# A change to a kernel

A Trainium2 kernel in raw Bass. Each change is traced through the code before it is run; then its result is given, and at the end why.

## The inputs

From the reference program:

~~~python
kernel_name = 'mk_early_fusion_d2_tok_img512_r4_1bf166'
~~~

The reference program's inputs, by name, type and shape:

~~~text
x: float32 [32, 3, 96, 96]
txt: float32 [32, 77, 128]
L0_tok_W_main: float32 [64, 768]
L0_tok_b_main: float32 [64]
L0_tok_W_sx: float32 [16, 768]
L0_tok_b_sx: float32 [16]
L0_tok_W_sy: float32 [16, 768]
L0_tok_b_sy: float32 [16]
L0_tok_ln_g: float32 [128]
L0_tok_ln_b: float32 [128]
L0_attn_qkv1_w: float32 [128, 384]
L0_attn_qkv2_w: float32 [128, 384]
L0_attn_proj_w: float32 [128, 128]
L0_attn_conv1_w: float32 [16, 6]
L0_attn_conv1_b: float32 [16]
L0_attn_conv2_w: float32 [4, 16]
L0_attn_conv2_b: float32 [4]
L0_attn_chain_logit: float32 []
L0_ffn_Wg: float32 [128, 8]
L0_ffn_W1: float32 [8, 128, 256]
L0_ffn_b1: float32 [8, 256]
L0_ffn_W2: float32 [8, 256, 128]
L0_ffn_b2: float32 [8, 128]
L1_attn_Wq: float32 [128, 128]
L1_attn_bq: float32 [128]
L1_attn_Wk: float32 [128, 128]
L1_attn_bk: float32 [128]
L1_attn_Wv: float32 [128, 128]
L1_attn_bv: float32 [128]
L1_attn_Wo: float32 [128, 128]
L1_attn_bo: float32 [128]
L1_attn_rel_k: float32 [137, 16]
L1_attn_rel_v: float32 [137, 16]
L1_ffn_router_w: float32 [128, 8]
L1_ffn_router_b: float32 [8]
L1_ffn_Wi: float32 [8, 128, 512]
L1_ffn_Wh: float32 [8, 128, 512]
L1_ffn_b: float32 [8, 512]
L1_ffn_Wo: float32 [8, 128, 128]
L1_ffn_bo: float32 [8, 128]
~~~

## The kernel

This version passes the check below. Parts that the changes do not touch are left out, as marked.

~~~python
from contextlib import ExitStack, contextmanager
import numpy as np
import concourse.bass as bass
from concourse import mybir
F32 = mybir.dt.float32
F16 = mybir.dt.float16
ALU = mybir.AluOpType
ACT = mybir.ActivationFunctionType
AX_X = mybir.AxisListType.X
B = 32
NT = 36
TX = 77
N = NT + TX
D = 128
H = 8
# ... lines 16 to 18 left out
HB = 4
# ... lines 20 to 22 left out
    def done(self, instruction):
        instruction.then_inc(self.sem, 1)
        self.n += 1
        self.engine.wait_ge(self.sem, self.base + self.n)
# ... lines 27 to 37 left out
    def sb(self, name, shape, dtype=F32):
        return self.ctx.enter_context(self.nc.sbuf_tensor(f"{self.name}_{name}", shape, dtype))
# ... lines 40 to 46 left out
def signal(engine, instruction, sem, count):
    instruction.then_inc(sem, 1)
    engine.wait_ge(sem, count)
# ... lines 50 to 69 left out
def norm_and_turn(nc, name, h, hT, ps, ident, eps, hn=None, gate=None, gate_in=None, gate_count=0):
    M, G, BY_ACT = 8, B // 8, 6
# ... lines 72 to 147 left out
def front(nc, h, hT, ps, ident, eps, dram, next_loads, w_chain, next_in):
    CW, M, G, PARTS = 14, 8, B // 8, 4
    COLS = M * NT
    with Phase(nc, "front") as ph:
        sb = ph.sb
# ... lines 153 to 165 left out
        with ph.block() as block:
# ... lines 167 to 185 left out
            def _(pe):
# ... lines 187 to 201 left out
                def turn_tokens(g):
                    pe.wait_ge(s["tokT_ready"], g + 1)
                    after(pe, s["tok_normed"], M * (g - 1))
                    for i in range(M):
                        tr = pe.transpose(ps[0:NT, 2 + 2 * (g % 2) + i // 4, i % 4 * D:(i % 4 + 1) * D],
                                          tokT[:, g % 2, i * NT:(i + 1) * NT], ident[:])
                    tr.then_inc(s["tok_turned"], 1)
                def turn_rows(g):
                    for half in range(2):
                        after(pe, s["hT_ready"], 2 * (g - 1) + half + 1)
                        for i in range(4 * half, 4 * half + 4):
                            pe.wait_ge(s["row_normed"], M * g + i + 1)
                            tr = pe.transpose(ps[:, 6 + half, i % 4 * N:(i % 4 + 1) * N], hn[:, g % 2, i, :], ident[0:N, 0:N])
# ... lines 215 to 318 left out
def logic_attention(nc, h, hT, ps, ident, eps, dram):
    W = H * N
    R, G, C = 16, 7, 6
    RING, SAVED = 8, 5
    UNITS, STEPS, PAIRS = 15, 8, 4
    HALF = HB * N
    PV, FIRST = N + DK, 6
    CA, CB, GA, X, Y = 0, 2, 4, 6, 7
    SCORED = (0, 2, 4, 6)
    maps = nc.dram_tensor("la_maps", (SAVED, N, C, W), F32, kind="Internal").ap()
    with Phase(nc, "la") as ph:
        sb = ph.sb
# ... lines 331 to 342 left out
        consts_in = ph.sem("consts_in")
# ... lines 344 to 346 left out
        P, PT = sb("P", [N, 2, 2, H, PV]), sb("PT", [N, 2, W])
# ... lines 348 to 354 left out
        T, ych, yT = sb("T", [N, D]), sb("ych", [128, 4, N]), sb("yT", [128, N])
        top, total, inv = sb("top", [N, 2, H]), sb("total", [N, 2 * H]), sb("inv", [N, 2 * H])
# ... lines 357 to 386 left out
        with ph.block() as block:
            @block.sync
            def _(sp):
                sp.wait_ge(s["zeroed"], 1)
                def maps_in(n, g):
                    at = G * n + g
# ... lines 393 to 478 left out
            def _(pe):
                def conv(c, g):
# ... lines 481 to 485 left out
                    for i in range(4 if g < G else 1):
# ... lines 487 to 492 left out
                        rows = slice(32 * i, 32 * i + 32)
# ... lines 494 to 510 left out
                def score(z, i, part):
# ... lines 512 to 522 left out
                    for t in range(2):
                        for bank in range(2):
                            j = 2 * part + bank
                            rows = slice(32 * j, 32 * j + 32)
# ... lines 527 to 530 left out
                def turn_softmax(f, i):
                    pe.wait_ge(s["P_ready"], 2 * f + i + 1)
                    after(pe, s["ln_ready"], 2 * f)
                    for hd in range(H):
                        tr = pe.transpose(ps[0:N, (CB, CA)[i] + hd // HB, col(hd % HB)], P[:, f % 2, i, hd, 0:N], ident[0:N, 0:N])
# ... lines 536 to 545 left out
                def left_product(f):
                    pe.wait_ge(s["PT2_out"], f + 1)
                    pe.wait_ge(s["V_ready"], f + 1)
                    for hd in range(H):
                        bank, at = (CA + hd // 3, hd % 3) if hd < FIRST else (X, hd - FIRST)
# ... lines 551 to 555 left out
                def turn_mix(e):
# ... lines 557 to 559 left out
                    for hd in range(H):
                        tr = pe.transpose(ps[0:N, GA + hd // HB, col(hd % HB)], mix[:, e % 2, col(hd)], ident[0:N, 0:N])
# ... lines 562 to 700 left out
            def _(dve):
# ... lines 702 to 725 left out
                def mixing(m, i):
                    A = mix[:, m % 2]
                    S1, S2, chain = S[:, m % 4, 0], S[:, m % 4, 1], Cr[:, m % 3]
                    if i == 1:
# ... lines 730 to 732 left out
                        done = dve.scalar_tensor_tensor(A, gate[:, 2], -0.5, gate[:, 0], ALU.mult, ALU.add)
                    elif i == 2:
                        dve.wait_ge(s["soft_ready"], m + 1)
                        done = dve.scalar_tensor_tensor(soft[:], gate[:, 1], 1.0, soft[:], ALU.add, ALU.mult)
                    elif i == 3:
                        done = dve.scalar_tensor_tensor(chain, gate[:, 3], 1.0, chain, ALU.add, ALU.mult)
                    elif i == 4:
                        dve.wait_ge(s["mix_step"], 5 * m + 3)
                        done = dve.scalar_tensor_tensor(A, A, 0.5, S2, ALU.add, ALU.mult)
                    elif i == 5:
                        dve.wait_ge(s["mix_step"], 5 * m + 4)
                        done = dve.scalar_tensor_tensor(A, S1, 2.0, A, ALU.mult, ALU.add)
                    done.then_inc(s["mix_step"], 1)
# ... lines 746 to 748 left out
                def mix_sum(m):
                    A = mix[:, m % 2]
# ... lines 751 to 753 left out
                    dve.tensor_reduce(mix_top[:], by_head(A), AX_X, ALU.max).then_inc(s["mix_top_step"], 1)
                def mix_shift(m):
                    A = by_head(mix[:, m % 2])
                    dve.wait_ge(s["mix_top_step"], 2 * m + 2)
                    dve.tensor_tensor(A, A, per_head(mix_top[:]), ALU.subtract).then_inc(s["mixed"], 1)
# ... lines 759 to 770 left out
                def mix_total_of(m):
# ... lines 772 to 774 left out
                    dve.reciprocal(mix_inv[:], mix_total[:]).then_inc(s["E_inv"], 1)
# ... lines 776 to 809 left out
                dve.wait_ge(consts_in, ALL_IN)
# ... lines 811 to 851 left out
def expert_choice(nc, h, hT, ps, ident, eps, dram):
    E, F, TOP, PLACES = 8, 256, 2 * N // 8, 32
    HALF, Q = B // 2, 4
    GROUPS = HALF // Q
    with Phase(nc, "ec") as ph:
        sb = ph.sb
# ... lines 858 to 862 left out
        consts_in, gate_in = ph.sem("consts_in"), ph.sem("gate_in")
        with ph.block() as block:
            @block.sync
            def _(sp):
                sp.dma_start(w_gate[:], dram["ec_w_gate"]).then_inc(gate_in, 16)
                sp.dma_start(place_no[:], dram["ec_place_no"].partition_broadcast(N)).then_inc(consts_in, 16)
                sp.dma_start(b1[:], dram["ec_b1"]).then_inc(consts_in, 16)
                sp.dma_start(w1[:], dram["ec_w1"]).then_inc(consts_in, 16)
                sp.dma_start(w2[:], dram["ec_w2"]).then_inc(consts_in, 16)
                sp.dma_start(b2[:].rearrange("p e d -> p (e d)"), dram["ec_b2"].partition_broadcast(128)).then_inc(consts_in, 16)
# ... lines 873 to 875 left out
        rows = sb("rows", [128, 2, N])
        left, best = sb("left", [128, 2, N]), sb("best", [128, 2, 4, 8])
# ... lines 878 to 887 left out
        wide = [N, B, E]
        def images(q):
            return slice(Q * q, Q * q + Q)
        with ph.block() as block:
            @block.tensor
            def _(pe):
                def gather(q):
                    pe.wait_ge(s["hot_ready"], q + 1)
# ... lines 896 to 900 left out
                def turn(q):
                    pe.wait_ge(s["weighted_ready"], q + 1)
                    after(pe, s["back_ready"], q)
                    for e in range(E):
                        tr = pe.transpose(ps[:, 2 + e // HB, e % HB * N:(e % HB + 1) * N],
                                          weighted[:, q % 2, e].rearrange("p i s -> p (i s)"), ident[0:N, 0:N])
                    tr.then_inc(s["turned"], 1)
# ... lines 908 to 915 left out
                def second(n):
                    pe.wait_ge(s["hid_ready"], 2 * n + 2)
                    after(pe, s["out_ready"], n - 1)
                    for g in range(GROUPS):
                        for c in range(2):
                            mm = pe.matmul(ps[:, 6 + n % 2, g * D:(g + 1) * D], hid[:, n % 2, c, images(g)].rearrange("p i s -> p (i s)"),
                                           w2[:, n % E, c, :], start=(c == 0), stop=(c == 1))
                    mm.then_inc(s["out_made"], 1)
# ... lines 924 to 936 left out
                pe.wait_ge(consts_in, 80)
                pe.wait_ge(s["gate_ready"], 1)
                for k in range(2):
                    tr = pe.transpose(ps[:, 1, k * N:(k + 1) * N], gate[:, k * HALF:(k + 1) * HALF, :].rearrange("p b e -> p (b e)"),
                                      ident[0:N, 0:N])
                tr.then_inc(s["rows_made"], 1)
                for k in range(2):
                    pe.wait_ge(s["chosen"], k + 1)
                    pe.transpose(ps[0:N, 6 + k, 0:128], rank[:, k, :], ident[:]).then_inc(s["turned_back"], 1)
# ... lines 946 to 962 left out
            def _(act):
# ... lines 964 to 975 left out
                act.activation(gate[:], gate[:], ACT.Exp).then_inc(s["raised"], 1)
# ... lines 977 to 984 left out
            def _(dve):
                steps = Steps(dve, s["dve_step"])
                def one_hot(q):
# ... lines 988 to 997 left out
                def take_back(q):
                    dve.wait_ge(s["turned"], q + 1)
                    dve.tensor_copy(back[:, q].rearrange("p (k e) n -> p k (e n)", k=2), ps[:, 2:4, 0:HB * N]).then_inc(s["back_ready"], 1)
                def take_result(n):
                    k, e = n // E, n % E
                    dve.wait_ge(s["out_made"], n + 1)
                    dve.tensor_tensor(result[:, GROUPS * k:GROUPS * (k + 1), e, :], ps[:, 6 + n % 2, :].rearrange("p (g d) -> p g d", d=D),
                                      b2[:, e, :].unsqueeze(1).broadcast_to([128, GROUPS, D]), ALU.add).then_inc(s["out_ready"], 1)
# ... lines 1006 to 1014 left out
                dve.tensor_tensor(gate[:].rearrange("p (k i) e -> p k i e", i=4), scores,
                                  by_bank.unsqueeze(3).broadcast_to([N, B // 4, 4, E]), ALU.subtract).then_inc(s["shifted"], 1)
# ... lines 1017 to 1023 left out
                for k in range(2):
# ... lines 1025 to 1038 left out
                    dve.tensor_tensor(rank[:, k, :], rank[:, k, :], above[:, k, :], ALU.mult).then_inc(s["chosen"], 1)
# ... lines 1040 to 1059 left out
def relative_attention(nc, h, hT, ps, ident, eps, dram):
# ... lines 1061 to 1066 left out
    HALVES = ((0, 16), (16, G4))
    Q4 = 4
    SETS = 3
    with Phase(nc, "ra") as ph:
        sb = ph.sb
# ... lines 1072 to 1077 left out
        rows = [(b_v, "ra_b_v"), (b_out, "ra_b_out")]
        ALL_IN = 16 * (len(loads) + len(rows))
        consts_in = ph.sem("consts_in")
        with ph.block() as block:
            @block.sync
            def _(sp):
                for tile, name in loads:
                    sp.dma_start(tile[:], dram[name]).then_inc(consts_in, 16)
                for tile, name in rows:
                    sp.dma_start(tile[:], dram[name].partition_broadcast(N)).then_inc(consts_in, 16)
# ... lines 1088 to 1092 left out
        top, total, inv = sb("top", [N, 2, H]), sb("total", [N, 2, H]), sb("inv", [N, 2, H])
# ... lines 1094 to 1099 left out
        pick = q_room[:, SEL_AT:SEL_AT + H * D].rearrange("p (h c) -> p h c", h=H)
# ... lines 1101 to 1112 left out
        with ph.block() as block:
            @block.sync
            def _(sp):
# ... lines 1116 to 1118 left out
                sp.dma_start(pick, dram["ra_pick"]).then_inc(s["tables_in"], 16)
            @block.gpsimd
            def _(pool):
                pool.wait_ge(consts_in, ALL_IN)
                pool.wait_ge(s["bias_set"], 1)
                pool.tensor_tensor(h[:], h[:], b_out[:].unsqueeze(1).broadcast_to([N, B, D]), ALU.add).then_inc(s["bias_added"], 1)
                for b in range(B):
                    pool.wait_ge(s["inv_ready"], b + 1)
                    zb = by_head(z[:, b % 4])
                    pool.tensor_tensor(zb, zb, inv[:, b % 2].unsqueeze(2).broadcast_to([N, H, N]), ALU.mult).then_inc(s["normed"], 1)
            @block.tensor
            def _(pe):
# ... lines 1131 to 1168 left out
                def turn(b):
                    pe.wait_ge(s["normed"], b + 1)
                    if b:
                        pe.wait_ge(s["weights_ready"], b)
                    for hd in range(H):
                        part, bank, t = hd // 4, hd // 2 % 2, hd % 2
                        place_of = 4 * bank + 2 * part + t
                        tr = pe.transpose(ps[0:N, 6 + hd // HB, hd % HB * N:(hd % HB + 1) * N],
                                          z[:, b % 4, place_of * N:(place_of + 1) * N], ident[0:N, 0:N])
                    tr.then_inc(s["turned"], 1)
                def far_values(v):
                    if v >= 4:
                        pe.wait_ge(s["y2_dve"] if v % 2 else s["y2_act"], (v - 4) // 2 + 1)
                    for g in range(2 * v, min(2 * v + 2, G4)):
                        for r in range(4):
                            at = 4 * g + r
# ... lines 1185 to 1188 left out
                def place(c):
                    lo, hi = HALVES[c]
# ... lines 1191 to 1220 left out
                pe.wait_ge(consts_in, ALL_IN)
# ... lines 1222 to 1257 left out
            def far_values_out(v):
                n = len(range(2 * v, min(2 * v + 2, G4)))
                lo = 2 * v % 16
                return y2[:, lo:lo + n, :], ps[:, v % 4, 0:n * 256].rearrange("p (g x) -> p g x", g=n)
            def placed(c, r):
                lo, hi = HALVES[c]
                at = range(4 * lo + r, min(4 * hi, N), 4)
                return y2T[:, at[0]:at[-1] + 1:4, :], ps[:, 4 + r, 0:len(at) * B].rearrange("p (g b) -> p g b", b=B)
            @block.scalar
            def _(act):
                act.wait_ge(consts_in, ALL_IN)
# ... lines 1269 to 1275 left out
                for u in range(CHUNKS):
                    act.wait_ge(s["far_made"], u + 1)
                    act.activation(*far_out(u, 0), ACT.Copy).then_inc(s["far_act"], 1)
                for b in range(B):
# ... lines 1280 to 1282 left out
                    if b >= 4:
                        act.wait_ge(s["turned"], b - 3)
                    for place_of in range(H):
                        bank, at = place_of // HB, place_of % HB * N
                        a = act.activation(z[:, b % 4, place_of * N:(place_of + 1) * N],
                                           ps[0:N, 2 * (b % SETS) + bank, at:at + N], ACT.Exp,
                                           bias=top[:, b % 2, place_of:place_of + 1],
                                           accum_out=total[:, b % 2, place_of:place_of + 1])
                    a.then_inc(s["raised"], 1)
                for v in range(0, 15, 2):
                    if v == 8:
                        act.wait_ge(s["pick_made"], 1)
                        for r in range(2):
                            a = act.activation(*placed(0, r), ACT.Copy)
                        a.then_inc(s["pick_act"], 1)
                    act.wait_ge(s["y2_made"], v + 1)
                    act.activation(*far_values_out(v), ACT.Copy).then_inc(s["y2_act"], 1)
                act.wait_ge(s["pick_made"], 2)
                for r in range(2):
                    a = act.activation(*placed(1, r), ACT.Copy)
                a.then_inc(s["pick_act"], 1)
            @block.vector
            def _(dve):
                def largest(b):
# ... lines 1307 to 1309 left out
                    dve.tensor_reduce(top[:, b % 2].rearrange("p (k s) -> p k s", k=2), x, AX_X, ALU.max, negate=True)\
                       .then_inc(s["top_ready"], 1)
                def invert(b):
                    dve.wait_ge(s["raised"], b + 1)
                    after(dve, s["normed"], b - 1)
                    dve.reciprocal(inv[:, b % 2], total[:, b % 2]).then_inc(s["inv_ready"], 1)
                def weights_out(b):
                    dve.wait_ge(s["turned"], b + 1)
                    dve.tensor_copy(weights[:, :, b, :].rearrange("k (c h) n -> k c h n", c=2),
                                    ps[0:N, 6:8, 0:HB * N].rearrange("p c (h n) -> p c h n", h=HB)).then_inc(s["weights_ready"], 1)
                def near_out(c):
# ... lines 1321 to 1327 left out
                    signal(dve, dve.scalar_tensor_tensor(y, x[0], half_mask[:, 0:1], far, ALU.mult, ALU.add), s["yT_half"], c + 1)
# ... lines 1329 to 1334 left out
                dve.wait_ge(consts_in, ALL_IN)
                dve.tensor_scalar(q_bias[:], q_scale[:], b_q[:], None, ALU.mult).then_inc(s["bias_set"], 1)
                for c in range(B // Q4):
# ... lines 1338 to 1340 left out
                    dve.tensor_tensor(V[:, Q4 * c:Q4 * c + Q4, :], ps[0:N, bank + 2, :].rearrange("p (b d) -> p b d", d=D),
                                      b_v[:].unsqueeze(1).broadcast_to([N, Q4, D]), ALU.add).then_inc(s["kv_ready"], 1)
# ... lines 1343 to 1345 left out
                for b in range(B + 3):
# ... lines 1347 to 1350 left out
                    if b >= 3:
                        weights_out(b - 3)
# ... lines 1353 to 1367 left out
                    if c + 1 < B // Q4:
                        near_out(c + 1)
                    add(c)
def lstm_experts(nc, h, hT, ps, ident, eps, dram, out):
    E, K, T = 8, 2, B
    C = K * N
# ... lines 1374 to 1379 stand in the diff
    with Phase(nc, "ls") as ph:
        sb = ph.sb
        w_in, w_rec = sb("w_in", [D, E, 4, D]), sb("w_rec", [D, E, 4, D])
        w_route, b_route, order = sb("w_route", [D, E]), sb("b_route", [N, E]), sb("order", [N, E])
        w_in_loaded, w_rec_loaded, route_in = ph.sem("w_in_loaded"), ph.sem("w_rec_loaded"), ph.sem("route_in")
        with ph.block() as block:
            @block.sync
            def _(sp):
                sp.dma_start(w_route[:], dram["ls_w_route"]).then_inc(route_in, 16)
                sp.dma_start(b_route[:], dram["ls_b_route"].partition_broadcast(N)).then_inc(route_in, 16)
                sp.dma_start(order[:], dram["ls_order"].partition_broadcast(N)).then_inc(route_in, 16)
                sp.dma_start(w_in[:], dram["ls_w_in"]).then_inc(w_in_loaded, 16)
                sp.dma_start(w_rec[:], dram["ls_w_rec"]).then_inc(w_rec_loaded, 16)
# ... lines 1393 to 1401 stand in the diff
        w_row = sb("w_row", [E * K, 2, N])
        w_in_parts, w_rec_parts = sb("w_in_parts", [D, 2, E, 4, D], F16), sb("w_rec_parts", [D, 2, E, 4, D], F16)
        hT_parts = sb("hT_parts", [D, T, 2, NP], F16)
        xm = sb("xm", [D, 2, E, K, 2, NP], F16)
        gates = sb("gates", [D, 2, 3, 2 * C])
        cells = sb("cells", [D, P, 2, 2 * C])
        prod = sb("prod", [D, 2, 2 * C])
# ... lines 1409 to 1431 stand in the diff
                                 m_dram[t * E * K:(t + 1) * E * K, :].rearrange("r n -> (r n)").partition_broadcast(D)
                                 ).then_inc(choices_in[k], 16)
# ... lines 1434 to 1439 stand in the diff
                    sp.dma_start(w_all[:, k].rearrange("p e c -> p (e c)"),
                                 w_dram[rows, :].rearrange("r n -> (r n)").partition_broadcast(D)).then_inc(weights_in[k], 16)
                    sp.dma_start(w_row[:, k], w_dram[rows, :]).then_inc(weights_in[k], 16)
                def result(t):
# ... lines 1444 to 1451 stand in the diff
                masks(2)
                for t in range(2, T):
                    if t + 1 < T:
# ... lines 1455 to 1460 stand in the diff
            @block.tensor
            def _(pe):
                def outputs(t):
                    pe.wait_ge(s["hc_ready"], P * (t + 1))
                    if t:
                        pe.wait_ge(s["y_added"], t)
# ... lines 1467 to 1485 stand in the diff
                            out_j = ps[:, n % 3 * 2 + j // 2, j % 2 * 256:j % 2 * 256 + C]
                            for w, x in PASSES:
                                mm = pe.matmul(out_j, w_in_parts[:, w, e, j, :], xm[:, t % 2, e, :, x, 0:N],
                                               start=((w, x) == PASSES[0]), stop=(t == 0 and (w, x) == PASSES[-1]))
# ... lines 1490 to 1501 stand in the diff
                                pe.wait_ge(weights_in[0], 32)
                            outputs(t - 1)
# ... lines 1504 to 1512 stand in the diff
                    return act.activation(dst, ps[:, n % 3 * 2 + j // 2, j % 2 * 256:j % 2 * 256 + C],
                                          ACT.Tanh if j == 3 else ACT.Sigmoid, bias=bias[:, e, j:j + 1])
                def cell_tanh(q):
                    act.wait_ge(s["cell_ready"], q + 1)
                    if q:
                        act.wait_ge(s["state_ready"], q)
                    act.activation(tc[:], cells[:, q % P, 1], ACT.Tanh).then_inc(s["tc_ready"], 1)
                def high_part(q):
# ... lines 1521 to 1537 stand in the diff
                        n = 2 * q + side
                        act.wait_ge(s["gates_made"], n + 1)
                        if side == 0 and q >= 2:
                            act.wait_ge(s["state_ready"], q - 1)
                        if side == 0 and q >= P:
                            act.wait_ge(s["products_ready"], q - P + 1)
                        for j in range(4):
                            g = gate(n, j)
                            if side == 1 and j == 1 and q:
                                high_part(q - 1)
# ... lines 1548 to 1561 stand in the diff
                    dve.tensor_tensor(xm[:, t % 2, pair].rearrange("p e k i n -> p (e k) i n"),
                                      hT_parts[:, t].unsqueeze(1).broadcast_to([D, 2 * K, 2, NP]),
                                      m_all[:, t % 2, pair].rearrange("p e k n -> p (e k) n").unsqueeze(2).broadcast_to([D, 2 * K, 2, NP]),
                                      ALU.mult).then_inc(s["xm_ready"], 1)
                def new_state(q):
                    dve.wait_ge(s["tc_ready"], q + 1)
# ... lines 1568 to 1580 left out
                def low_part(q):
                    p = q % P
                    dve.wait_ge(s["high_ready"], q + 1)
                    pair = [state_parts[:, i, 2 * p:2 * p + 2].rearrange("p e c -> p (e c)") for i in range(2)]
                    dve.tensor_tensor(pair[1], state[:], pair[0], ALU.subtract).then_inc(s["low_ready"], 1)
# ... lines 1586 to 1591 left out
                def new_cell(q):
                    p = q % P
                    dve.wait_ge(s["gates_ready"], 2 * q + 2)
                    if q:
                        dve.wait_ge(s["cell_ready"], q)
                    signal(dve, dve.tensor_tensor(prod[:], gates[:, q % 2, 0:2], cells[:, p], ALU.mult), s["products_ready"], q + 1)
                    if q >= P:
                        dve.wait_ge(s["tc_ready"], q - P + 1)
                    dve.tensor_tensor(cells[:, p, 1], prod[:, 0], prod[:, 1], ALU.add).then_inc(s["cell_ready"], 1)
# ... lines 1601 to 1653 stand in the diff
                new_state(q)
                weigh(q)
                low_part(q)
                choose(q)
                add_outputs(T - 1)
def build(nc, dram, out):
    with ExitStack() as ctx:
        def sb(name, shape):
            return ctx.enter_context(nc.sbuf_tensor(name, shape, F32))
        h = sb("h", [N, B, D])
        hT = sb("hT", [D, B, N])
        ident = sb("ident", [128, 128])
        eps = sb("eps", [128, 1])
        ps = ctx.enter_context(nc.psum_tensor("ps", [128, 8, BANK], F32))
        const_in = ctx.enter_context(nc.semaphore("const_in"))
        eps_set = ctx.enter_context(nc.semaphore("eps_set"))
        with nc.Block() as block:
            @block.sync
            def _(sp):
                sp.dma_start(ident[:], dram["ident"]).then_inc(const_in, 16)
# ... lines 1674 to 1678 left out
        logic_attention(nc, h, hT, ps, ident, eps, dram)
        expert_choice(nc, h, hT, ps, ident, eps, dram)
        relative_attention(nc, h, hT, ps, ident, eps, dram)
        lstm_experts(nc, h, hT, ps, ident, eps, dram, out)
def host_layout(a):
    P = {}
# ... lines 1685 to 1709 left out
    P["ident"] = np.eye(128, dtype=np.float32)
# ... lines 1711 to 1721 left out
    P["la_w1_rows"] = np.where(c8[:, None] < 6, a["L0_attn_conv1_w"].T[c8 % 6], 0).astype(np.float32)
    P["la_g_hot"] = (row[:, None] // 16 == np.arange(8).reshape(2, 4).T.reshape(-1)).astype(np.float32)
    P["la_w2_rows"] = a["L0_attn_conv2_w"].T[row % 16]
# ... lines 1725 to 1739 left out
    P["ra_rel_k"] = np.tile(a["L1_attn_rel_k"][place].T, (H, 1))
# ... lines 1741 to 1747 left out
    pick = np.zeros((4, 32, H, D), np.float32)
    for hd in range(H):
        pick[:, np.arange(DK), hd, hd * DK + np.arange(DK)] = 1.0
    P["ra_pick"] = pick.reshape(128, H, D)
# ... lines 1752 to 1770 left out
~~~

## The check

Each version is built for the chip and then run in the instruction-level simulator with its race detector on. The run must end, and the outputs must be finite and agree with the reference within bounds. A version can fail by a data race, a semaphore race, a deadlock, NaN or inf, wrong values, a read of memory that it has not written, or a refusal by the build. The simulator fills memory that was never written with NaN and refuses most reads of bytes that still belong to an earlier tile. The race detector takes semaphore waits and drains, with what follows from them, as order. Queue order serves between TensorE's matmuls and transposes, except in the row-tile case below; on another engine it does not order a compute instruction's write after an earlier compute instruction's read, whatever the distance. It also counts as data races, when nothing orders them, two engines on one PSUM bank and 32-partition quadrant, reads included; two matmuls from different row tiles of one tiling mode into one bank and quadrant; and two Pool instructions in which different Q7 cores both read or both write the same 16 partitions, the cores being counted from each operand's start partition. A wait on an engine's compute instruction covers its earlier compute instructions. Most reads of SBUF or PSUM bytes last written under another tensor's name are refused, padding included.

## Change 1, to the kernel above

~~~diff
--- before.py
+++ after.py
@@ -1374,6 +1374,8 @@
     P = E // 2
     NP = N + 1
     PASSES = ((0, 0), (0, 1), (1, 0))
+    M, SPREAD = 8, (2, 4, 5, 7)
+    PARTS_OF = ((0, 2), (2, 8), (8, 16), (16, 24), (24, 32))
     m_dram = nc.dram_tensor("ls_masks", (T * E * K, NP), F16, kind="Internal").ap()
     w_dram = nc.dram_tensor("ls_weights", (T * E * K, N), F32, kind="Internal").ap()
     halves = (slice(0, N - 1), slice(N - 1, N))
@@ -1393,9 +1395,10 @@
         norm_and_turn(nc, "ls_norm", h, hT, ps, ident, eps, gate=w_route, gate_in=route_in, gate_count=48)
         logit, pick = sb("logit", [N, T, E]), sb("pick", [N, T, E])
         best, late = sb("best", [N, K, T]), sb("late", [N, T])
-        ratio, weight = sb("ratio", [N, T]), sb("weight", [N, K, T])
+        gap, weight = sb("gap", [N, T]), sb("weight", [N, K, T])
         mask, wmask = sb("mask", [N, T, E, K]), sb("wmask", [N, T, E, K])
         turned_m, turned_w = sb("turned_m", [128, 4, NP], F16), sb("turned_w", [128, 4, N])
+        one_hot = sb("one_hot", [16, 16], F16)
         bias = sb("bias", [D, E, 4])
         w_out, b_out = sb("w_out", [D, E, D]), sb("b_out", [E * K, D])
         m_all, w_all = sb("m_all", [D, 2, E, K, NP], F16), sb("w_all", [D, 2, E, C])
@@ -1409,23 +1412,31 @@
         tc, state = sb("tc", [D, 2 * C]), sb("state", [D, 2 * C])
         state_parts = sb("state_parts", [D, 2, E, C], F16)
         wh, hc = sb("wh", [D, 2, K, N]), sb("hc", [D, E, N])
-        names = ("consts_in gap_ready ratio_ready masks_ready turned_made turned_ready turned_stored "
-                 "hT_high hT_low w_in_high w_in_low w_rec_high w_rec_low choices_in0 choices_in1 weights_in0 weights_in1 "
+        names = ("consts_in gap_ready second_ready masks_ready wmasks_ready m_turned w_turned m_ready w_ready m_stored w_stored spread "
+                 "hT_high hT_low w_in_high w_in_low w_rec_high w_rec_low hot_ready choices_in0 choices_in1 weights_in0 weights_in1 "
                  "zero_set xm_ready gates_made gates_ready products_ready cell_ready tc_ready state_ready high_ready low_ready "
                  "wh_ready hc_ready y_made y_added rows_out dve_step").split()
         s = {n: ph.sem(n) for n in names}
         choices_in, weights_in = ([s[f"{n}_in{k}"] for k in range(2)] for n in ("choices", "weights"))
-        wide = [N, T, E]
+        wide = [N, M, E]
+        by_part = hT_parts[:].rearrange("p t i n -> p i t n")
+        def steps_of(g):
+            return slice(M * g, M * g + M)
+        def pair_of(p):
+            return slice(2 * p, 2 * p + 2)
         with ph.block() as block:
             @block.sync
             def _(sp):
                 for tile, name in ((bias, "ls_bias"), (w_out, "ls_w_out"), (b_out, "ls_b_out")):
                     sp.dma_start(tile[:], dram[name]).then_inc(s["consts_in"], 16)
-                for i, (rows, turned) in enumerate(((m_dram, turned_m), (w_dram, turned_w))):
-                    sp.wait_ge(s["turned_ready"], i + 1)
-                    sp.dma_start(rows.rearrange("(k p) n -> p k n", p=128), turned[:]).then_inc(s["turned_stored"], 16)
+                def store(g):
+                    sp.wait_ge(s["m_ready"], g + 1)
+                    sp.dma_start(m_dram[128 * g:128 * g + 128, :], turned_m[:, g, :]).then_inc(s["m_stored"], 16)
+                    sp.wait_ge(s["w_ready"], g + 1)
+                    sp.dma_start(w_dram[128 * g:128 * g + 128, :], turned_w[:, g, :]).then_inc(s["w_stored"], 16)
                 def masks(t):
                     k = t % 2
+                    sp.wait_ge(s["m_stored"], 16 * (t // M + 1))
                     if t >= 2:
                         sp.wait_ge(s["xm_ready"], P * (t - 1))
                     sp.dma_start(m_all[:, k].rearrange("p e k n -> p (e k n)"),
@@ -1434,6 +1445,7 @@
                 def weights(t):
                     k = t % 2
                     rows = slice(t * E * K, (t + 1) * E * K)
+                    sp.wait_ge(s["w_stored"], 16 * (t // M + 1))
                     if t >= 2:
                         sp.wait_ge(s["wh_ready"], P * (t - 1))
                         sp.wait_ge(s["y_made"], t - 1)
@@ -1444,8 +1456,7 @@
                     sp.wait_ge(s["y_added"], t + 1)
                     for part in halves:
                         sp.dma_start(out[t, part], h[part, t, :]).then_inc(s["rows_out"], 16)
-                sp.wait_ge(s["turned_stored"], 32)
-                masks(0)
+                store(0)
                 masks(1)
                 weights(0)
                 weights(1)
@@ -1455,6 +1466,8 @@
                         masks(t + 1)
                     weights(t)
                     result(t - 2)
+                    if 3 <= t <= 5:
+                        store(t - 2)
                 result(T - 2)
                 result(T - 1)
                 sp.wait_ge(s["rows_out"], 32 * T)
@@ -1467,19 +1480,33 @@
                     for e in range(E):
                         pe.matmul(ps[0:N, 7, 0:D], hc[:, e], w_out[:, e, :], start=(e == 0), stop=False)
                     pe.matmul(ps[0:N, 7, 0:D], w_row[:, t % 2], b_out[:], start=False, stop=True).then_inc(s["y_made"], 1)
-                for i, m in enumerate((mask, wmask)):
-                    pe.wait_ge(s["masks_ready"], i + 1)
-                    for k in range(4):
-                        tr = pe.transpose(ps[:, i, k * N:(k + 1) * N], m[:, 8 * k:8 * k + 8].rearrange("p t e k -> p (t e k)"),
-                                          ident[0:N, 0:N])
-                    tr.then_inc(s["turned_made"], 1)
-                pe.wait_ge(s["turned_ready"], 2)
-                pe.wait_ge(s["w_in_low"], 1)
+                def turn(g, at, m, made):
+                    tr = pe.transpose(ps[:, 6, at:at + N], m[:, steps_of(g)].rearrange("p t e k -> p (t e k)"), ident[0:N, 0:N])
+                    tr.then_inc(made, 1)
+                def turn_masks(g):
+                    pe.wait_ge(s["masks_ready"], g + 1)
+                    turn(g, 0, mask, s["m_turned"])
+                def turn_weights(g):
+                    pe.wait_ge(s["wmasks_ready"], g + 1)
+                    turn(g, 256, wmask, s["w_turned"])
+                turn_masks(0)
+                pe.wait_ge(s["m_ready"], 1)
+                pe.wait_ge(s["hot_ready"], 1)
+                for p in range(P):
+                    for i in range(2 * K):
+                        r = 2 * K * p + i
+                        mm = pe.matmul(ps[:, SPREAD[p], i * N:(i + 1) * N], one_hot[:, r:r + 1].broadcast_to([E * K, D]),
+                                       turned_m[0:E * K, 0, 0:N], start=True, stop=True)
+                    mm.then_inc(s["spread"], 1)
                 for t in range(T):
                     for e in range(E):
                         n = E * t + e
                         if e % 2 == 0:
                             pe.wait_ge(s["xm_ready"], P * t + e // 2 + 1)
+                            if t == 0:
+                                pe.wait_ge(s["w_in_low"], e // 2 + 1)
+                            if n == 2:
+                                pe.wait_ge(s["xm_ready"], 3)
                         if n >= 3:
                             pe.wait_ge(s["gates_ready"], n - 2)
                         for j in range(4):
@@ -1490,12 +1517,17 @@
                             if t:
                                 if j == 0:
                                     pe.wait_ge(s["low_ready"], P * (t - 1) + e // 2 + 1)
-                                    if t == 1 and e == 0:
-                                        pe.wait_ge(s["w_rec_low"], 1)
+                                    if t == 1 and e % 2 == 0:
+                                        pe.wait_ge(s["w_rec_low"], e // 2 + 1)
                                 for w, x in PASSES:
                                     mm = pe.matmul(out_j, w_rec_parts[:, w, e, j, :], state_parts[:, x, e], start=False,
                                                    stop=((w, x) == PASSES[-1]))
                         mm.then_inc(s["gates_made"], 1)
+                        if n == 0:
+                            turn_weights(0)
+                        if 2 <= t <= 4 and e == 1:
+                            turn_masks(t - 1)
+                            turn_weights(t - 1)
                         if e == 3 and t:
                             if t == 1:
                                 pe.wait_ge(s["consts_in"], 48)
@@ -1504,9 +1536,18 @@
                 outputs(T - 1)
             @block.scalar
             def _(act):
-                def turn(i, dst):
-                    act.wait_ge(s["turned_made"], i + 1)
-                    act.activation(dst, ps[:, i, 0:4 * N].rearrange("p (k n) -> p k n", k=4), ACT.Copy).then_inc(s["turned_ready"], 1)
+                def masks_out(g):
+                    act.wait_ge(s["m_turned"], g + 1)
+                    act.activation(turned_m[:, g, 0:N], ps[:, 6, 0:N], ACT.Copy).then_inc(s["m_ready"], 1)
+                def weights_out(g):
+                    act.wait_ge(s["w_turned"], g + 1)
+                    act.activation(turned_w[:, g, :], ps[:, 6, 256:256 + N], ACT.Copy).then_inc(s["w_ready"], 1)
+                def second(g):
+                    act.wait_ge(s["gap_ready"], g + 1)
+                    act.activation(weight[:, 1, steps_of(g)], gap[:, steps_of(g)], ACT.Sigmoid).then_inc(s["second_ready"], 1)
+                def hT_high(c):
+                    lo, hi = PARTS_OF[c]
+                    act.activation(by_part[:, 0, lo:hi, 0:N], hT[:, lo:hi, :], ACT.Copy).then_inc(s["hT_high"], 1)
                 def gate(n, j):
                     e, slot, side = n % E, n // 2 % 2, slice(n % 2 * C, (n % 2 + 1) * C)
                     dst = cells[:, e // 2, 0, side] if j == 3 else gates[:, slot, j, side]
@@ -1521,17 +1562,15 @@
                     act.wait_ge(s["state_ready"], q + 1)
                     act.activation(state_parts[:, 0, q % P * 2:q % P * 2 + 2].rearrange("p e c -> p (e c)"), state[:],
                                    ACT.Copy).then_inc(s["high_ready"], 1)
-                by_part = hT_parts[:].rearrange("p t i n -> p i t n")
-                act.activation(by_part[:, 0, :, 0:N], hT[:], ACT.Copy).then_inc(s["hT_high"], 1)
+                hT_high(0)
                 act.wait_ge(w_in_loaded, 16)
-                act.activation(w_in_parts[:, 0], w_in[:], ACT.Copy).then_inc(s["w_in_high"], 1)
-                act.wait_ge(w_rec_loaded, 16)
-                act.activation(w_rec_parts[:, 0], w_rec[:], ACT.Copy).then_inc(s["w_rec_high"], 1)
-                act.wait_ge(s["gap_ready"], 1)
-                act.activation(ratio[:], ratio[:], ACT.Exp).then_inc(s["ratio_ready"], 1)
-                act.wait_ge(s["zero_set"], 1)
-                turn(0, turned_m[:, :, 0:N])
-                turn(1, turned_w[:])
+                for p in range(P):
+                    act.activation(w_in_parts[:, 0, pair_of(p)], w_in[:, pair_of(p)], ACT.Copy).then_inc(s["w_in_high"], 1)
+                    if p == 1:
+                        act.wait_ge(s["zero_set"], 1)
+                        masks_out(0)
+                        second(0)
+                weights_out(0)
                 act.wait_ge(s["consts_in"], 48)
                 for q in range(P * T):
                     for side in range(2):
@@ -1548,14 +1587,33 @@
                         g.then_inc(s["gates_ready"], 1)
                         if side == 0 and q:
                             cell_tanh(q - 1)
+                    t, p = q // P, q % P
+                    if t == 0:
+                        if p == 0:
+                            act.wait_ge(w_rec_loaded, 16)
+                        act.activation(w_rec_parts[:, 0, pair_of(p)], w_rec[:, pair_of(p)], ACT.Copy).then_inc(s["w_rec_high"], 1)
+                        if p == 2:
+                            hT_high(1)
+                    if 1 <= t <= 3 and p == 0:
+                        hT_high(t + 1)
+                    if 1 <= t <= 3 and p == 2:
+                        second(t)
+                    if 2 <= t <= 4 and p == 1:
+                        masks_out(t - 1)
+                        weights_out(t - 1)
                 cell_tanh(P * T - 1)
                 high_part(P * T - 1)
             @block.vector
             def _(dve):
                 steps = Steps(dve, s["dve_step"])
+                def spread_inputs(p):
+                    dve.wait_ge(s["spread"], p + 1)
+                    x = xm[:, 0, pair_of(p), :, :, 0:N].rearrange("p e k i n -> p (e k) i n")
+                    m = ps[:, SPREAD[p], 0:2 * C].rearrange("p (r n) -> p r n", n=N)
+                    dve.tensor_tensor(x, hT_parts[:, 0, :, 0:N].unsqueeze(1).broadcast_to([D, 2 * K, 2, N]),
+                                      m.unsqueeze(2).broadcast_to([D, 2 * K, 2, N]), ALU.mult).then_inc(s["xm_ready"], 1)
                 def mask_inputs(t, p):
-                    q = P * t + p
-                    dve.wait_ge(choices_in[t % 2], 16 * (t // 2 + 1))
+                    dve.wait_ge(choices_in[t % 2], 16 * ((t + 1) // 2))
                     if t >= 2:
                         dve.wait_ge(s["gates_made"], E * (t - 2) + 2 * p + 2)
                     pair = slice(2 * p, 2 * p + 2)
@@ -1601,53 +1659,88 @@
                 def add_outputs(t):
                     dve.wait_ge(s["y_made"], t + 1)
                     dve.tensor_tensor(h[:, t, :], ps[0:N, 7, 0:D], h[:, t, :], ALU.add).then_inc(s["y_added"], 1)
-                signal(dve, dve.memset(turned_m[:, :, N:NP], 0.0), s["zero_set"], 1)
-                signal(dve, dve.memset(hT_parts[:, :, :, N:NP], 0.0), s["zero_set"], 2)
-                by_part = hT_parts[:].rearrange("p t i n -> p i t n")
+                def choice(g, k):
+                    at = steps_of(g)
+                    top = best[:, k, at]
+                    chosen = mask[:, at, :, k]
+                    steps.done(dve.tensor_reduce(top, logit[:, at], AX_X, ALU.max))
+                    steps.done(dve.tensor_tensor(pick[:, at], logit[:, at], top.unsqueeze(2).broadcast_to(wide), ALU.is_equal))
+                    steps.done(dve.tensor_tensor(pick[:, at], pick[:, at], order[:].unsqueeze(1).broadcast_to(wide), ALU.mult))
+                    steps.done(dve.tensor_reduce(late[:, at], pick[:, at], AX_X, ALU.max))
+                    picked = dve.tensor_tensor(chosen, pick[:, at], late[:, at].unsqueeze(2).broadcast_to(wide), ALU.is_equal)
+                    if k == 1:
+                        signal(dve, picked, s["masks_ready"], g + 1)
+                        dve.tensor_tensor(gap[:, at], best[:, 1, at], best[:, 0, at], ALU.subtract).then_inc(s["gap_ready"], 1)
+                    else:
+                        steps.done(picked)
+                        steps.done(dve.tensor_scalar(pick[:, at], chosen, -1e38, None, ALU.mult))
+                        steps.done(dve.tensor_tensor(logit[:, at], logit[:, at], pick[:, at], ALU.add))
+                def weigh_choices(g):
+                    at = steps_of(g)
+                    dve.wait_ge(s["second_ready"], g + 1)
+                    steps.done(dve.tensor_scalar(weight[:, 0, at], weight[:, 1, at], -1.0, 1.0, ALU.mult, ALU.add))
+                    for k in range(K):
+                        w = dve.tensor_tensor(wmask[:, at, :, k], mask[:, at, :, k], weight[:, k, at].unsqueeze(2).broadcast_to(wide),
+                                              ALU.mult)
+                    w.then_inc(s["wmasks_ready"], 1)
+                def hT_low(c):
+                    lo, hi = PARTS_OF[c]
+                    dve.wait_ge(s["hT_high"], c + 1)
+                    signal(dve, dve.tensor_tensor(by_part[:, 1, lo:hi, 0:N], hT[:, lo:hi, :], by_part[:, 0, lo:hi, 0:N], ALU.subtract),
+                           s["hT_low"], c + 1)
+                def w_in_low(p):
+                    dve.wait_ge(s["w_in_high"], p + 1)
+                    dve.tensor_tensor(w_in_parts[:, 1, pair_of(p)], w_in[:, pair_of(p)], w_in_parts[:, 0, pair_of(p)], ALU.subtract)\
+                       .then_inc(s["w_in_low"], 1)
+                def w_rec_low(p):
+                    dve.wait_ge(s["w_rec_high"], p + 1)
+                    dve.tensor_tensor(w_rec_parts[:, 1, pair_of(p)], w_rec[:, pair_of(p)], w_rec_parts[:, 0, pair_of(p)], ALU.subtract)\
+                       .then_inc(s["w_rec_low"], 1)
                 dve.wait_ge(route_in, 48)
                 steps.done(dve.tensor_tensor(logit[:].rearrange("p (k i) e -> p k i e", i=4), scores_of(ps),
                                              b_route[:].unsqueeze(1).unsqueeze(1).broadcast_to([N, T // 4, 4, E]), ALU.add))
-                for k in range(K):
-                    chosen = mask[:, :, :, k]
-                    steps.done(dve.tensor_reduce(best[:, k, :], logit[:], AX_X, ALU.max))
-                    steps.done(dve.tensor_tensor(pick[:], logit[:], best[:, k, :].unsqueeze(2).broadcast_to(wide), ALU.is_equal))
-                    steps.done(dve.tensor_tensor(pick[:], pick[:], order[:].unsqueeze(1).broadcast_to(wide), ALU.mult))
-                    steps.done(dve.tensor_reduce(late[:], pick[:], AX_X, ALU.max))
-                    picked = dve.tensor_tensor(chosen, pick[:], late[:].unsqueeze(2).broadcast_to(wide), ALU.is_equal)
-                    if k == 1:
-                        signal(dve, picked, s["masks_ready"], 1)
-                    else:
-                        steps.done(picked)
-                        steps.done(dve.tensor_scalar(pick[:], chosen, -1e38, None, ALU.mult))
-                        steps.done(dve.tensor_tensor(logit[:], logit[:], pick[:], ALU.add))
-                signal(dve, dve.tensor_tensor(ratio[:], best[:, 1, :], best[:, 0, :], ALU.subtract), s["gap_ready"], 1)
-                dve.wait_ge(s["hT_high"], 1)
-                signal(dve, dve.tensor_tensor(by_part[:, 1, :, 0:N], hT[:], by_part[:, 0, :, 0:N], ALU.subtract), s["hT_low"], 1)
-                dve.wait_ge(s["ratio_ready"], 1)
-                steps.done(dve.tensor_scalar(late[:], ratio[:], 1.0, None, ALU.add))
-                steps.done(dve.reciprocal(weight[:, 0, :], late[:]))
-                steps.done(dve.tensor_tensor(weight[:, 1, :], ratio[:], weight[:, 0, :], ALU.mult))
-                for k in range(K):
-                    w = dve.tensor_tensor(wmask[:, :, :, k], mask[:, :, :, k], weight[:, k, :].unsqueeze(2).broadcast_to(wide), ALU.mult)
-                    if k == 1:
-                        w.then_inc(s["masks_ready"], 1)
-                dve.wait_ge(s["w_in_high"], 1)
-                dve.tensor_tensor(w_in_parts[:, 1], w_in[:], w_in_parts[:, 0], ALU.subtract).then_inc(s["w_in_low"], 1)
+                dve.tensor_copy(one_hot[:], ident[0:E * K, 0:E * K]).then_inc(s["hot_ready"], 1)
+                signal(dve, dve.memset(turned_m[:, :, N:NP], 0.0), s["zero_set"], 1)
+                choice(0, 0)
+                choice(0, 1)
+                signal(dve, dve.memset(hT_parts[:, :, :, N:NP], 0.0), s["zero_set"], 2)
+                hT_low(0)
+                w_in_low(0)
+                spread_inputs(0)
+                weigh_choices(0)
+                w_in_low(1)
+                spread_inputs(1)
+                spread_inputs(2)
+                w_in_low(2)
+                spread_inputs(3)
+                w_in_low(3)
                 signal(dve, dve.memset(cells[:, :, 1], 0.0), s["zero_set"], 3)
-                for p in range(P):
-                    mask_inputs(0, p)
-                dve.wait_ge(s["w_rec_high"], 1)
-                dve.tensor_tensor(w_rec_parts[:, 1], w_rec[:], w_rec_parts[:, 0], ALU.subtract).then_inc(s["w_rec_low"], 1)
                 for q in range(P * T):
                     if q:
                         new_state(q - 1)
-                    if q // P + 1 < T:
-                        mask_inputs(q // P + 1, q % P)
+                    t, p = q // P, q % P
+                    if 0 < t < T - 1:
+                        mask_inputs(t + 1, p)
                     if q:
+                        low_part(q - 1)
                         weigh(q - 1)
-                        low_part(q - 1)
                         choose(q - 1)
                     new_cell(q)
+                    if t == 0:
+                        w_rec_low(p)
+                        if p >= 2:
+                            mask_inputs(1, 2 * p - 4)
+                            mask_inputs(1, 2 * p - 3)
+                        if p == 3:
+                            hT_low(1)
+                    if 1 <= t <= 3:
+                        if p == 0:
+                            choice(t, 0)
+                        if p == 1:
+                            choice(t, 1)
+                            hT_low(t + 1)
+                        if p == 3:
+                            weigh_choices(t)
                     if q % P == 3 and q >= P:
                         add_outputs(q // P - 1)
                 q = P * T - 1
~~~

### Trace

1. Hunks in order.
 - Constants: `M, SPREAD`, `PARTS_OF`.
 - Tiles: `gap` replaces `ratio`; new `one_hot` [16,16] F16.
 - Semaphores: split into `m_*`/`w_*`, plus `spread`, `hot_ready`, `second_ready`, `wmasks_ready`.
 - SP: `store(g)` per 8 steps on `m_stored`/`w_stored`; `masks(0)` removed; stores 1 to 3 inside the loop.
 - PE: transposes into bank 6 (columns 0 and 256); one-hot matmuls into banks 2, 4, 5, 7; per-pair weight waits.
 - ACT: conversions in pieces, Sigmoid for the second weight, copies out of bank 6.
 - DVE: `spread_inputs`, `choice`, `weigh_choices`, partial lows; `low_part` now before `weigh`; `choices_in` count changed.

2. New operands. `one_hot[:, r:r+1].broadcast_to([E * K, D])` is a [16,128] stationary operand with column step 0, against F16 `turned_m[0:16, 0, 0:N]`. It gives ps[d,n] = turned_m[r,n]. Row r = 4p+i is t=0, e=2p+i//2, k=i%2, matching `p e k i n -> p (e k) i n`. Four outputs take 4*113 = 452 fp32, inside a bank. Each has `start=True`; that clears bits, not data, and nothing accumulates. `spread_inputs` has one PSUM input, and three free dims like `mask_inputs`. Legal.

3. Are the first reads written? `one_hot` is copied before `hot_ready`. The `turned_m` pad is memset under `zero_set` 1, awaited by ACT before `masks_out(0)`. `spread_inputs` leaves column N of `xm[:, 0]` unwritten, but PE reads `0:N` only. `mask_inputs(1, p)` uses `hT_parts[:, 1]`; `PARTS_OF[0]` = (0,2) covers it, with the pad under `zero_set` 2. `hT_low(1)` at q=3 precedes `mask_inputs(2, 0)` at q=4. Written in time.

4. Spread banks against gate banks. n=0 uses banks 0,1; n=1 uses 2,3; n=2 uses 4,5. DVE reads bank 2 in `spread_inputs(0)`, and n=0 already waits for `xm_ready` 1. Banks 4 and 5 are read by p=1,2; n=2 waits `xm_ready` 3. Bank 7 (p=3) is next written by `outputs(0)` at n=11, after `xm_ready` 4 at n=6. The DVE score read precedes `masks_ready` 1, which gates all of these PE writes. No bank conflict.

5. Bank 6. For g=0, PE waits `m_ready` 1 before `turn_weights(0)`. For g=1 there is no `m_ready` wait between `turn_masks(1)` and `turn_weights(1)` at n=17: can ACT read the mask half during the second transpose? ACT calls `masks_out(1)` after q=9, whose side 1 waited `gates_made` 20. PE makes that increment at n=19, after both transposes. Conversely, `turn_masks(2)` at n=25 follows `gates_ready` 23, an ACT increment after `weights_out(1)`. Ordered by the gate semaphores.

6. Deadlock at the start. ACT: hT_high(0), w_in_high 1 and 2, then masks_out(0) and second(0), w_in_high 3 and 4, weights_out(0). The last needs PE past n=0, hence `xm_ready` 1, `w_in_low` 1 and `wmasks_ready` 1. DVE supplies them through `w_in_low(0)`, `spread_inputs(0)` and `weigh_choices(0)`, needing only earlier ACT work and PE's `spread` matmuls. n=3 needs `gates_ready` 1, which ACT gives afterwards. At t=0 DVE waits `w_rec_high` p+1, which ACT issues after q=p. `mask_inputs(1,0)` at q=2 needs `masks(1)`, which needs only `store(0)`. No cycle.

7. Later groups. `choice(1,1)` at q=5 gives `masks_ready` 2; ACT `second(1)` follows q=6; DVE `weigh_choices(1)` follows q=7; PE turns at n=17; ACT copies after q=9; SP stores at t=3. The g=3 store is at t=5, and step 24 is needed much later. `choices_in` counts: t=1 gives 16; t=2 gives 16 (first fill of slot 0, as `masks(0)` is gone); t=31 gives 256, sixteen odd fills. These agree.

8. `low_part` before `weigh`. Whether `new_state` waits on a semaphore that still covers `weigh` is in lines left out; nothing is concluded from it. `low_part` itself overwrites state pieces whose PE readers are covered by `new_cell`'s `gates_ready` wait.

9. Values. Sigmoid(best1−best0) is the second softmax weight, and `weight*-1+1` is the first. Transposed row t*16+e*2+k lands in `m_dram[128*g + row]`, as `masks(t)` reads it. Correct.

10. The store semaphores. `store(g)` ends with `.then_inc(s["m_stored"], 16)` and `.then_inc(s["w_stored"], 16)`; readers wait `16 * (t // M + 1)`. Is one store complete before the next is issued? `masks(1)` waits 16 with only store 0 issued: exact. In the loop, store(1) is issued at t=3, store(2) at t=4, store(3) at t=5. Between them, SP meets masks(5), masks(6), weights(4), weights(5), all with t // 8 = 0, so they wait only for 16. `result` waits `y_added`, and `store` waits `m_ready`/`w_ready`; none asks for an earlier store's count.

11. First wait for 32: `masks(8)`, called at t=7. By then stores 1, 2 and 3 have all been issued, and `m_stored` can receive 48 beyond the first 16. The wait for 32 can be met by part or all of store 2 or 3 while store 1 is unfinished. That holds only if no other wait covers store 1. The Trainium skill's DMA page warns of exactly this: two DMAs in flight sharing one semaphore can fill the count for one another, and the same queue does not order completions. `weights(8)` on `w_stored` has the same form, and so have the waits for 48 (t=16); only 64 is the total. Could the long interval close it? The elapsed steps order only work reached through semaphores; no wait before `masks(8)` asks `m_stored` for 32.

12. Comparison within the kernel: `choices_in` and `weights_in` are split by parity and refilled only after consumption, and `rows_out` is awaited only at its total. So `m_stored` is a distinct pattern, not a repetition of theirs.

13. Weighing. Shapes, banks, first reads and progress close. The remaining fault is the intermediate wait on `m_stored` (then `w_stored`), met first at `masks(8)`. The simulated values may well be right, since the stores finish long before. The same gap would also leave a DRAM read of `m_dram` unordered after its write, but its root is a wait that different increments can meet, so a semaphore race is the forecast. Some doubt remains whether the detector treats transfers of one issuing queue as ordered.

Verdict before the run: it fails with a semaphore race (chance of passing: 30 in 100).

### Result

The version passed the check.

## Why change 1 passed

A near version deadlocked:

~~~text
DeadlockException: Deadlock detected!
simulate(): machine quiescent with 5 timeline(s) still parked — deadlock:
  Core 0: DVE waits for SP, SP waits for ACT, ACT waits for DVE.
  Core 0: DVE is stuck at I-30234 (EventSemaphore, just before kernel.py:1634): ls_weights_in0 (Sem126) is 0 and must be >= 32. SP I-20522 (DMACopy, kernel.py:1452) would add 16, but comes 2 instructions after I-20518, where SP is stuck; 31 more instructions would add to it.
[cut]
~~~

From that version to this one (the hunks that bear on the fault; 3 others are left out):

~~~diff
--- before.py
+++ after.py
@@ -1375,5 +1375,5 @@
     NP = N + 1
     PASSES = ((0, 0), (0, 1), (1, 0))
-    M, SPREAD = 8, 4
+    M, SPREAD = 8, (2, 4, 5, 7)
     PARTS_OF = ((0, 2), (2, 8), (8, 16), (16, 24), (24, 32))
     m_dram = nc.dram_tensor("ls_masks", (T * E * K, NP), F16, kind="Internal").ap()
@@ -1506,4 +1506,6 @@
                             if t == 0:
                                 pe.wait_ge(s["w_in_low"], e // 2 + 1)
+                            if n == 2:
+                                pe.wait_ge(s["xm_ready"], 3)
                         if n >= 3:
                             pe.wait_ge(s["gates_ready"], n - 2)
@@ -1522,5 +1524,5 @@
                                                    stop=((w, x) == PASSES[-1]))
                         mm.then_inc(s["gates_made"], 1)
-                        if t == 0 and e == 6:
+                        if n == 0:
                             turn_weights(0)
                         if 2 <= t <= 4 and e == 1:
@@ -1568,9 +1570,6 @@
                         act.wait_ge(s["zero_set"], 1)
                         masks_out(0)
-                second(0)
-                act.wait_ge(w_rec_loaded, 16)
-                for p in range(P):
-                    act.activation(w_rec_parts[:, 0, pair_of(p)], w_rec[:, pair_of(p)], ACT.Copy).then_inc(s["w_rec_high"], 1)
-                hT_high(1)
+                        second(0)
+                weights_out(0)
                 act.wait_ge(s["consts_in"], 48)
                 for q in range(P * T):
@@ -1590,6 +1589,10 @@
                             cell_tanh(q - 1)
                     t, p = q // P, q % P
-                    if t == 0 and p == 3:
-                        weights_out(0)
+                    if t == 0:
+                        if p == 0:
+                            act.wait_ge(w_rec_loaded, 16)
+                        act.activation(w_rec_parts[:, 0, pair_of(p)], w_rec[:, pair_of(p)], ACT.Copy).then_inc(s["w_rec_high"], 1)
+                        if p == 2:
+                            hT_high(1)
                     if 1 <= t <= 3 and p == 0:
                         hT_high(t + 1)
~~~

The easiest place to break is the first weight store. `store(0)` waits `w_ready` 1, and `weights(0)` comes later on SP. DVE needs those weights before `new_cell(1)`.

In the near version `weights_out(0)` ran on ACT only after q=3, and PE turned the weights at e=6. The message says DVE waits for `ls_weights_in0`, SP for ACT, ACT for DVE. ACT's wait is likely `cell_tanh(1)` on `cell_ready` 2, at q=2. That increment comes from `new_cell(1)`, behind the DVE wait (likely in `weigh(0)`), so ACT never reached `weights_out(0)`.

Now PE turns at `if n == 0:` and ACT runs `weights_out(0)` before its q loop, so `w_ready` 1 needs no cell. The earlier turn writes bank 6, which `SPREAD = 4` would likely have used for p=2 (as 4 + p; the near version's line that uses it is not printed). `(2, 4, 5, 7)` avoids it, and `pe.wait_ge(s["xm_ready"], 3)` keeps n=2 off banks 4 and 5 until DVE has read them.

The `m_stored` and `w_stored` counts were not reported as races. An increment that a wait did not count is safe when it is ordered after the wait or after the increments that the wait counted; whether such an order held here is not shown. The pass settles nothing about those counts on a chip.

The trace in hindsight. Step 11 made the forecast: "The wait for 32 can be met by part or all of store 2 or 3 while store 1 is unfinished." By the Trainium skill's DMA page an SDMA engine's increment lands only after its earlier writes, and step 11 did not follow `masks(5)`, issued after store 1 and awaited through `xm_ready` before `masks(8)`; still, no printed wait orders store 1 before store 2. The assumption was that nothing else covers store 1's completion before the wait for 32. Step 13 named a doubt about transfers of one issuing queue, yet step 11 was given most of the weight. The printed rules do not state the checker's treatment, and the pass shows only that nothing was reported.

Step 6 closed "No cycle" without following `store(0)` to `weights(0)`, the DVE use of `weights_in` and `new_cell(1)`, the path on which the near version died. The printed `weights_out(0)` before `for q in range(P * T):` and `turn_weights(0)` at n=0 would have closed it: neither needs a second cell. Steps 4 and 5 hold on recount.

To carry over. When a preload is split and interleaved with a recurrent loop, follow the first item through every engine to its first consumer and check that no producer sits behind that consumer's own output. For stores that share one completion count, keep the DMA page's chip hazard separate from what the checker reports.
